# Chunked delta-rule attention with output norm and quantised gated feed-forward

A Trainium2 kernel in raw Bass, and a series of changes to it. Each change is traced through the code, then its result is given.

The kernel walks 16 spans of 256 tokens for two batches, two spans per loop trip, and each engine runs its own instruction stream. TensorE writes dense jobs into four PSUM banks `D[job % 4]` and small 32×32 products into four banks `T`. The Vector engine scales and masks gram matrices and solves a triangular system in `t_prob` for columns below `SPLIT`, Pool solves the remaining columns, and both start from zeros with `beta` on the diagonal. Feed-forward tiles pass through the `fuse` ring: `fuse_tile` on the Vector engine writes a slot, `high_part` on Activation rounds it and `low_part` on Pool stores the remainder. Counting semaphores such as `f_ready`, `fhi_ready`, `flo_ready`, `diag_ready` and `t_ready`, whose targets grow by a fixed amount per span, order all of this.

## The inputs

The reference program's inputs, by name, type and shape:

~~~text
L0_attn_hidden_states: float32 [2, 4096, 512]
L0_attn_Wq: float32 [512, 512]
L0_attn_Wk: float32 [512, 512]
L0_attn_Wv: float32 [512, 512]
L0_attn_Wb: float32 [512, 16]
L0_attn_o_norm_weight: float32 [32]
L0_attn_Wo: float32 [512, 512]
L0_ffn_gate_w: float32 [512, 1536]
L0_ffn_up_w: float32 [512, 1536]
L0_ffn_down_w: float32 [1536, 512]
L0_ffn_gate_scale: float32 [1536]
L0_ffn_up_scale: float32 [1536]
L0_ffn_down_scale: float32 [512]
~~~

## The kernel

This version passes the check below. Parts that the changes do not touch are left out, as marked.

~~~python
import concourse.bass as bass
from concourse import mybir
from contextlib import ExitStack
BATCH, LENGTH, DM = 2, 4096, 512
HEADS, DH = 16, 32
INNER = 1536
P = 128
SPAN_B = 256
SPANS = LENGTH // SPAN_B
TOK = BATCH * SPAN_B
TILES = TOK // P
CHUNK = 32
STEPS = SPAN_B // CHUNK
BC = BATCH * STEPS
QUADS = P // DH
MS = HEADS // QUADS
KT_ = DM // P
IC = INNER // P
LN_EPS = O_EPS = 1e-05
JOB_K, JOB_V, JOB_B, JOB_Q, JOB_WO, JOB_DN = 0, 4, 8, 9, 21, 41
PROJECTIONS = 13
XT_BANKS = [1, 2, 3, 1]
DENSE, XT_FIRST = 49, 4
DONE_XT = 44
TILED = 32
DONE_UW, DONE_CHAIN = 8, 16
V_STEPS, P_STEPS = 99, 57
FUSE_RING = 3
SPLIT = 13
LOW_AT = {18: 4, 20: 5, 23: 6, 26: 7}
OUT_AT = {6: 0, 9: 1, 11: 2, 13: 3}
FUSE_AT = {17: 4, 21: 5, 25: 6, 29: 7}
NEWTONS = 3
def gate_up_job(half):
    return 13 + half if half < 8 else 17 + half
def done_dense(job):
    return job if job < JOB_DN + 3 else DENSE - 1
def delta_block_kernel(nc: bass.Bass, x: bass.AP, wq: bass.AP, wk: bass.AP, wv: bass.AP, wb: bass.AP,
                       onw: bass.AP, wo: bass.AP, gate_w: bass.AP, up_w: bass.AP, down_w: bass.AP,
                       gate_s: bass.AP, up_s: bass.AP, down_s: bass.AP, out: bass.AP):
    F32, F16, BF16, I32 = mybir.dt.float32, mybir.dt.float16, mybir.dt.bfloat16, mybir.dt.int32
    ALU = mybir.AluOpType
    ACT = mybir.ActivationFunctionType
    AX = mybir.AxisListType.X
    x_v = x.rearrange("b (i h p) d -> b i p h d", h=2, p=P)
    out_v = out.rearrange("b (i h p) d -> b i p h d", h=2, p=P)
    ctx = ExitStack()
    with ctx:
        def sb(name, shape, dt=F32):
            return ctx.enter_context(nc.sbuf_tensor(name, shape, dt))
        def sem(name):
            return ctx.enter_context(nc.semaphore(name))
        w_hi = sb("w_hi", [P, KT_, 3 * DM + P], F16)
        w_lo = sb("w_lo", [P, KT_, 3 * DM + P], F16)
        wo_hi = sb("wo_hi", [P, MS, DM], F16)
        wo_lo = sb("wo_lo", [P, MS, DM], F16)
        wgu = sb("wgu", [P, KT_, 2 * INNER], F16)
        wd = sb("wd", [P, IC, DM], BF16)
        xs = sb("xs", [P, 2, TILES, DM])
        xt_hi = sb("xt_hi", [P, KT_, TOK], F16)
        xt_lo = sb("xt_lo", [P, KT_, TOK], F16)
        f_hi = sb("f_hi", [P, IC, TOK], F16)
        f_lo = sb("f_lo", [P, IC, TOK], F16)
        sg = sb("sg", [P, 2, TOK])
        fuse = sb("fuse", [P, FUSE_RING, TOK])
        kpv = sb("kpv", [P, 3, MS * BC * DH])
        qt = sb("qt", [P, MS * BC, DH])
        kq = sb("kq", [P, MS * BC, 2, CHUNK])
        at = sb("at", [P, 2048])
        mt = sb("mt", [P, 2048])
        outer_v = sb("outer_v", [P, 512])
        outer_p = sb("outer_p", [P, 256])
        state = sb("state", [P, BATCH, MS, DH])
        bt = sb("bt", [P, BC, CHUNK])
        tb = sb("tb", [P, MS, BC])
        beta = sb("beta", [P, MS * BC])
        ssk, ssq, sso = (sb(n, [P, MS * BC]) for n in ("ssk", "ssq", "sso"))
        rk, ro, newton = (sb(n, [P, MS * BC]) for n in ("rk", "ro", "newton"))
        q_scale = sb("q_scale", [P, 1])
        stats = sb("stats", [P, TILES, 6])
        mv = sb("mv", [P, TILES, 2])
        var_e = sb("var_e", [P, TILES])
        rstd = sb("rstd", [P, TILES])
        ident = sb("ident", [P, P])
        causal = sb("causal", [P, CHUNK])
        ones = sb("ones", [P, 1])
        neg_half = sb("neg_half", [P, MS * BC])
        pos_half = sb("pos_half", [P, IC])
        gs = sb("gs", [P, IC])
        us = sb("us", [P, IC])
        usf = sb("usf", [P, IC])
        row_inv = sb("row_inv", [P, IC])
        row_fs = sb("row_fs", [P, IC])
        bound = sb("bound", [P, 2 * IC])
        b_a = sb("b_a", [P, IC])
        b_b = sb("b_b", [P, IC])
        ds_row = sb("ds_row", [P, DM])
        onw4 = sb("onw4", [P, 1])
        wb_raw = sb("wb_raw", [P, KT_, HEADS])
        amax = sb("amax", [P, 5])
        amax_all = sb("amax_all", [P, 5])
        amax_e = sb("amax_e", [P, 5])
        w_scale = sb("w_scale", [P, 5])
        w_inv = sb("w_inv", [P, 5])
        D = [ctx.enter_context(nc.psum_tensor(f"D{b}", [P, 512], F32)) for b in range(4)]
        T = [ctx.enter_context(nc.psum_tensor(f"T{b}", [P, 512], F32)) for b in range(4)]
        kt, pt, vt = (kpv[:, i, :].rearrange("p (n d) -> p n d", d=DH) for i in range(3))
        a_nat = at[:, :].rearrange("p (g n s) -> p g n s", g=2, n=32)
        t_prob = at[:, :].rearrange("p (g i c) -> p g i c", g=2, i=CHUNK)
        m_prob = mt[:, :].rearrange("p (g j i) -> p g j i", g=2, j=CHUNK)
        tt = mt[:, :].rearrange("p (n t) -> p n t", t=CHUNK)
        xn = at[:, :].rearrange("p (j d) -> p j d", j=TILES)
        o_hi, o_lo = f_hi[:, IC - MS:, :], f_lo[:, IC - MS:, :]
        kq_flat = kq[:, :, :, :].rearrange("p n a t -> p (n a t)")
        o_t = kq_flat[:, 0:2048].rearrange("p (m n) -> p m n", m=MS)
        o_tok = kq_flat[:, 2048:4096]
        u_v = vt[:, :, :].rearrange("p (m b c) d -> p b c m d", m=MS, b=BATCH)
        ot_v = qt[:, :, :].rearrange("p (m b c) t -> p b c m t", m=MS, b=BATCH)
        sq_acc = f_hi[:, :, :].rearrange("p a b -> p (a b)").bitcast(F32)
        raw = [kq_flat[:, 0:INNER], kq_flat[:, INNER:2 * INNER]]
        magic = [at[:, 0:INNER], mt[:, 0:INNER]]
        vt_flat = vt[:, :, :].rearrange("p n d -> p (n d)")
        dense_done, tiled_done = sem("dense_done"), sem("tiled_done")
        x_loaded, y_stored = sem("x_loaded"), sem("y_stored")
        w_loaded = [sem(f"w_loaded{n}") for n in range(5)]
        small_loaded = sem("small_loaded")
        stage_loaded = [sem(f"stage_loaded{n}") for n in range(2)]
# ... lines 128 to 137 left out
        k_raw, q_raw, v_raw, b_raw = sem("k_raw"), sem("q_raw"), sem("v_raw"), sem("b_raw")
        k_sq, q_sq, tb_ready, v_ready = sem("k_sq"), sem("q_sq"), sem("tb_ready"), sem("v_ready")
        ssk_ready, rk_ready, kq_ready = sem("ssk_ready"), sem("rk_ready"), sem("kq_ready")
        m_ready, zero_ready, diag_ready, t_ready = sem("m_ready"), sem("zero_ready"), sem("diag_ready"), sem("t_ready")
        tt_ready, p_ready = sem("tt_ready"), sem("p_ready")
        u_ready, w_ready, r_ready, s_ready = sem("u_ready"), sem("w_ready"), sem("r_ready"), sem("s_ready")
# ... lines 144 to 149 left out
        def at_span(it, par, per_span, n=0):
            return it * (2 * per_span) + (par * per_span + n)
        block = ctx.enter_context(nc.Block())
        @block.sync
        def _(sp):
# ... lines 155 to 162 left out
            for h in range(QUADS):
                sp.dma_start(onw4[32 * h:32 * h + 32, :], onw.rearrange("(d o) -> d o", o=1), allow_slow_non_contiguous=True).then_inc(small_loaded, 16)
            sp.dma_start(gs[:, :], gate_s.rearrange("(c p) -> p c", p=P), allow_slow_non_contiguous=True).then_inc(small_loaded, 16)
            sp.dma_start(us[:, :], up_s.rearrange("(c p) -> p c", p=P), allow_slow_non_contiguous=True).then_inc(small_loaded, 16)
            sp.dma_start(ds_row[:, :], down_s.partition_broadcast(P)).then_inc(small_loaded, 16)
            for n in range(12):
# ... lines 169 to 180 left out
            def load_x(span, par):
                for b in range(BATCH):
                    sp.dma_start(xs[:, par, 2 * b:2 * b + 2, :], x_v[b, span]).then_inc(x_loaded, 16)
            def store_y(span, par):
                for b in range(BATCH):
                    sp.dma_start(out_v[b, span], xs[:, par, 2 * b:2 * b + 2, :]).then_inc(y_stored, 16)
# ... lines 187 to 205 left out
        def _(pe):
            def quads(out, lhs, rhs, start=True, stop=True):
                for h in range(QUADS):
                    s = slice(32 * h, 32 * h + 32)
                    last = nc.tensor.matmul(out[s], lhs[s], rhs[s], start=start, stop=stop)
                return last
            def transpose_xn(j, bank):
                for k in range(KT_):
                    last = nc.tensor.transpose(D[bank][:, k * P:(k + 1) * P], xn[:, j, k * P:(k + 1) * P], ident[:, :])
                last.then_inc(dense_done, 1)
            def project_out(j, bank):
                n = 0
                for m in range(MS):
                    for o_part, w in ((o_hi, wo_hi), (o_lo, wo_hi), (o_hi, wo_lo)):
                        last = nc.tensor.matmul(D[bank][:, :], o_part[:, m, j * P:(j + 1) * P], w[:, m, :],
                                                start=n == 0, stop=n == 3 * MS - 1)
                        n += 1
                last.then_inc(dense_done, 1)
# ... lines 224 to 236 left out
            def two_spans(it):
                for par in range(2):
                    def since(per_span, n=0):
                        return at_span(it, par, per_span, n)
                    def take(job):
# ... lines 242 to 254 left out
                        else:
                            half = before - (PROJECTIONS if before < JOB_WO else PROJECTIONS + TILES)
                            pe.wait_ge(f_ready if half % 2 else sg_ready, since(IC, half // 2 + 1))
                        return job % 4
                    pe.wait_ge(xt_lo_ready, since(TILES, TILES))
# ... lines 260 to 270 left out
                    def gate_up(half):
                        bank = take(gate_up_job(half))
                        ic, side = divmod(half, 2)
                        c = side * INNER + ic * P
                        for k in range(KT_):
                            nc.tensor.matmul(D[bank][:, :], wgu[:, k, c:c + P], xt_hi[:, k, :], start=k == 0, stop=False)
                            last = nc.tensor.matmul(D[bank][:, :], wgu[:, k, c:c + P], xt_lo[:, k, :],
                                                    start=False, stop=k == KT_ - 1)
                        last.then_inc(dense_done, 1)
                    def gram(g):
                        pe.wait_ge(kq_ready, since(MS, g // 2 + 1))
                        if g < 4:
                            pe.wait_ge(qs_ready if g < 2 else o_ready, since(STEPS))
                        else:
                            pe.wait_ge(p_ready, since(8, g - 3))
                        pe.nop(nofuse=True)
                        for n in range(8):
                            both = kq_flat.rearrange("p (n t) -> p n t", t=2 * CHUNK)[:, 8 * g + n, :]
                            last = quads(T[g % 4][:, 64 * n:64 * n + 64], both[:, 0:CHUNK], both)
                        last.then_inc(tiled_done, 1)
# ... lines 291 to 308 left out
                    def down(j, part):
                        bank = (JOB_DN + j) % 4
                        if j == 0:
                            pe.wait_ge(flo_ready, since(IC, 3 * part + 3))
                        for ic in range(3 * part, 3 * part + 3):
                            nc.tensor.matmul(D[bank][:, :], f_hi[:, ic, j * P:(j + 1) * P], wd[:, ic, :], start=ic == 0, stop=False)
                            last = nc.tensor.matmul(D[bank][:, :], f_lo[:, ic, j * P:(j + 1) * P], wd[:, ic, :],
                                                    start=False, stop=ic == IC - 1)
                        if part == 3:
                            last.then_inc(dense_done, 1)
# ... lines 319 to 358 left out
        def _(act):
            def evacuate_xt(j, bank):
                nc.scalar.activation(xt_hi[:, :, j * P:(j + 1) * P], D[bank][:, :].rearrange("p (k n) -> p k n", k=KT_),
                                     ACT.Copy).then_inc(xt_hi_ready, 1)
# ... lines 363 to 381 left out
            def o_squares(it, par):
                act.wait_ge(otok_ready, at_span(it, par, 1, 1))
                nc.scalar.activation(flat(pt), o_tok, ACT.Square, scale=q_scale[:, :]).then_inc(o_sq, 1)
            def o_high(it, par):
                act.wait_ge(ot_ready, at_span(it, par, 1, 1))
                nc.scalar.activation(o_hi, o_t, ACT.Copy).then_inc(ohi_ready, 1)
            def two_spans(it):
                for par in range(2):
                    def since(per_span, n=0):
                        return at_span(it, par, per_span, n)
                    def full(job):
                        act.wait_ge(dense_done, since(DENSE, XT_FIRST + done_dense(job) + 1))
                        return job % 4
                    o_squares(it, par)
                    act.wait_ge(k_raw, since(MS, MS))
                    nc.scalar.activation(at[:, :], flat(kt), ACT.Square, scale=w_inv[:, 1:2]).then_inc(k_sq, 1)
                    o_high(it, par)
                    act.wait_ge(v_raw, since(MS, MS))
                    nc.scalar.activation(flat(vt), flat(vt), ACT.Silu, scale=w_inv[:, 2:3]).then_inc(v_ready, 1)
                    act.wait_ge(b_raw, since(1, 1))
                    nc.scalar.activation(tb[:, :, :], bt[:, :, 0:MS].rearrange("p c m -> p m c"), ACT.Tanh,
                                         scale=w_inv[:, 3:4]).then_inc(tb_ready, 1)
                    for m in range(MS):
                        act.wait_ge(q_raw, since(MS, m + 1))
                        nc.scalar.activation(flat(pt)[:, m * TOK:(m + 1) * TOK], flat(qt)[:, m * TOK:(m + 1) * TOK],
                                             ACT.Square, scale=w_inv[:, 0:1]).then_inc(q_sq, 1)
                    def high_part(ic):
                        act.wait_ge(f_ready, since(IC, ic + 1))
                        nc.scalar.activation(f_hi[:, ic, :], fuse[:, ic % FUSE_RING, :], ACT.Copy).then_inc(fhi_ready, 1)
                    def silu_gate(ic):
                        bank = full(gate_up_job(2 * ic))
                        nc.scalar.activation(sg[:, ic % 2, :], D[bank][:, :], ACT.Silu,
                                             scale=gs[:, ic:ic + 1]).then_inc(sg_ready, 1)
                        if ic % 8:
                            high_part(ic - 1)
                    def copy_u(g):
                        act.wait_ge(w_ready, since(8, g + 1))
                        nc.scalar.activation(vt[:, 8 * g:8 * g + 8, :],
                                             T[g % 4][:, :].rearrange("p (n a d) -> p n a d", n=8, a=2)[:, :, 1, :],
                                             ACT.Copy).then_inc(u_ready, 1)
                    for ic in range(8):
                        silu_gate(ic)
                    high_part(7)
                    for g in range(8):
                        copy_u(g)
                        if g % 2 == 0:
                            silu_gate(8 + g // 2)
                    high_part(IC - 1)
                    for c in range(STEPS):
                        act.wait_ge(ws_read, since(STEPS, c + 1))
                        nc.scalar.activation(ot_v[:, :, c], T[c % 2][:, :].rearrange("p (b m a t) -> p b m a t", b=BATCH, m=MS, a=2)[:, :, :, 1, :],
                                             ACT.Copy).then_inc(qs_ready, 1)
                        if c == STEPS - 2:
                            for j in range(TILES):
                                act.wait_ge(dense_done, since(DENSE, XT_FIRST + DONE_XT + j + 1))
                                evacuate_xt(j, XT_BANKS[j])
            two_spans(0)
            with act.Fori(1, SPANS // 2) as it:
                two_spans(it)
            o_squares(SPANS // 2, 0)
            o_high(SPANS // 2, 0)
        @block.gpsimd
        def _(pool):
            nc.gpsimd.memset(ident[:, :], 0.0).then_inc(consts, 1)
            pool.wait_ge(consts, 1)
            nc.gpsimd.affine_select(out=ident[:, :], in_=ident[:, :], compare_op=ALU.not_equal, fill=1.0, base=0,
                                    pattern=[[-1, P]], channel_multiplier=1).then_inc(consts, 1)
            nc.gpsimd.memset(neg_half[:, :], -0.5)
            nc.gpsimd.memset(pos_half[:, :], 0.5)
            nc.gpsimd.memset(ones[:, :], 1.0)
            nc.gpsimd.memset(sq_acc, 0.0)
            nc.gpsimd.memset(causal[:, :], 1.0).then_inc(consts, 1)
            pool.wait_ge(consts, 3)
            for h in range(QUADS):
                c = causal[32 * h:32 * h + 32, :]
                nc.gpsimd.affine_select(out=c, in_=c, compare_op=ALU.is_ge, fill=0.0, base=0,
                                        pattern=[[1, CHUNK]], channel_multiplier=-1).then_inc(consts, 1)
                pool.wait_ge(consts, 4 + h)
            pool.wait_ge(var_ready, 1)
            nc.gpsimd.tensor_tensor(rstd[:, :], var_e[:, :], neg_half[:, 0:TILES], ALU.pow).then_inc(rstd_ready, 1)
            pool.wait_ge(amax_ready, 5)
            nc.gpsimd.partition_all_reduce(amax_all[:, :], amax[:, :], P, bass.bass_isa.ReduceOp.absmax).then_inc(amax_summed, 1)
            for n in range(8):
                acc = sq_acc[:, (n % 2) * INNER:(n % 2 + 1) * INNER]
                pool.wait_ge(sq_ready, n + 1)
                if n:
                    pool.wait_ge(sq_added, n)
                nc.gpsimd.tensor_tensor(acc, acc, vt_flat[:, 0:INNER], ALU.add).then_inc(sq_added, 1)
            pool.wait_ge(bound2_ready, 1)
            nc.gpsimd.tensor_tensor(b_b[:, :], b_a[:, :], pos_half[:, :], ALU.pow).then_inc(bound_ready, 1)
            pool.wait_ge(ffn_ready, 1)
            def inverse_root(x, y, step, after_last):
                for n in range(NEWTONS):
                    if n:
                        after_last()
                    step(nc.gpsimd.tensor_tensor(newton[:, :], y, y, ALU.mult))
                    after_last()
                    step(nc.gpsimd.tensor_tensor(newton[:, :], newton[:, :], x, ALU.mult))
                    after_last()
                    step(nc.gpsimd.tensor_scalar(newton[:, :], newton[:, :], -0.5, 1.5, ALU.mult, ALU.add))
                    after_last()
                    last = nc.gpsimd.tensor_tensor(y, y, newton[:, :], ALU.mult)
                    if n < NEWTONS - 1:
                        step(last)
                return last
            def o_norm(it, par, step, after_last):
                pool.wait_ge(sso_ready, at_span(it, par, 1, 1))
                inverse_root(sso[:, :], ro[:, :], step, after_last).then_inc(ro_ready, 1)
            def o_low(it, par):
                pool.wait_ge(ohi_ready, at_span(it, par, 1, 1))
                nc.gpsimd.tensor_tensor(o_lo, o_t, o_hi, ALU.subtract).then_inc(olo_ready, 1)
            def two_spans(it):
                for par in range(2):
                    def since(per_span, n=0):
                        return at_span(it, par, per_span, n)
                    steps = [0]
                    def step(ins):
                        ins.then_inc(p_step, 1)
                        steps[0] += 1
                    def after_last():
                        pool.wait_ge(p_step, since(P_STEPS, steps[0]))
                        pool.nop(nofuse=True)
                    o_norm(it, par, step, after_last)
                    pool.wait_ge(ssk_ready, since(1, 1))
                    inverse_root(ssk[:, :], rk[:, :], step, after_last).then_inc(rk_ready, 1)
                    o_low(it, par)
                    def low_part(ic):
                        pool.wait_ge(fhi_ready, since(IC, ic + 1))
                        pool.nop(nofuse=True)
                        nc.gpsimd.tensor_tensor(f_lo[:, ic, :], fuse[:, ic % FUSE_RING, :], f_hi[:, ic, :],
                                                ALU.subtract).then_inc(flo_ready, 1)
                    for ic in range(3):
                        low_part(ic)
                    pool.wait_ge(m_ready, since(2, 1))
                    pool.nop(nofuse=True)
                    nc.gpsimd.memset(at[:, 0:1024], 0.0).then_inc(zero_ready, 1)
                    low_part(3)
                    pool.wait_ge(diag_ready, since(1, 1))
                    pool.nop(nofuse=True)
                    for j in range(SPLIT, CHUNK - 1):
                        rows, cols = CHUNK - 1 - j, j + 1 - SPLIT
                        shape = [P, 2, rows, cols]
                        tmp = outer_p[:, 0:2 * rows * cols].rearrange("p (g i c) -> p g i c", g=2, c=cols)
                        if j > SPLIT:
                            after_last()
                        step(nc.gpsimd.tensor_tensor(tmp, m_prob[:, :, j, j + 1:].unsqueeze(3).to_broadcast(shape),
                                                     t_prob[:, :, j, SPLIT:j + 1].unsqueeze(2).to_broadcast(shape), ALU.mult))
                        after_last()
                        rest = t_prob[:, :, j + 1:, SPLIT:j + 1]
                        ins = nc.gpsimd.tensor_tensor(rest, rest, tmp, ALU.subtract)
                        if j < CHUNK - 2:
                            step(ins)
                        else:
                            ins.then_inc(t_ready, 1)
                        if j in LOW_AT:
                            low_part(LOW_AT[j])
                    for ic in range(8, IC):
                        low_part(ic)
                    assert steps[0] == P_STEPS, steps
                    def add_down(j):
                        pool.wait_ge(dn_ready, since(TILES, j + 1))
                        pool.nop(nofuse=True)
                        nc.gpsimd.tensor_tensor(xs[:, par, j, :], xs[:, par, j, :], fuse[:, j % 2, :], ALU.add).then_inc(acc_ready, 1)
                    pool.wait_ge(var_ready, since(1, 2))
                    nc.gpsimd.tensor_tensor(rstd[:, :], var_e[:, :], neg_half[:, 0:TILES], ALU.pow).then_inc(rstd_ready, 1)
                    for j in range(TILES):
                        add_down(j)
            two_spans(0)
            with pool.Fori(1, SPANS // 2) as it:
                two_spans(it)
            count = [0]
            def last_step(ins):
                ins.then_inc(p_step, 1)
                count[0] += 1
            def after_last():
                pool.wait_ge(p_step, P_STEPS * SPANS + count[0])
            o_norm(SPANS // 2, 0, last_step, after_last)
            o_low(SPANS // 2, 0)
        @block.vector
        def _(dve):
            def layer_norm_stats(j, par):
                return nc.vector.bn_stats(stats[:, j, :], xs[:, par, j, :])
            def layer_norm_apply(j, par):
                return nc.vector.tensor_scalar(xn[:, j, :], xs[:, par, j, :], mv[:, j, 0:1], rstd[:, j:j + 1],
                                               ALU.subtract, ALU.mult)
            def low_xt(j, bank):
                nc.vector.tensor_tensor(xt_lo[:, :, j * P:(j + 1) * P], D[bank][:, :].rearrange("p (k n) -> p k n", k=KT_),
                                        xt_hi[:, :, j * P:(j + 1) * P], ALU.subtract).then_inc(xt_lo_ready, 1)
            done = [0]
            def one(ins):
                ins.then_inc(set_v, 1)
                done[0] += 1
                dve.wait_ge(set_v, done[0])
# ... lines 575 to 592 left out
            for n, src in enumerate((flat(qt), flat(kt), flat(vt), wb_raw[:, :, :].rearrange("p k c -> p (k c)"), flat(pt))):
                dve.wait_ge(w_loaded[n], 16)
                nc.vector.tensor_reduce(amax[:, n:n + 1], src, AX, ALU.max, apply_absolute_value=True).then_inc(amax_ready, 1)
            dve.wait_ge(amax_summed, 1)
            one(nc.vector.tensor_scalar(amax_all[:, :], amax_all[:, :], 2.0 ** -100, None, ALU.max))
# ... lines 598 to 607 left out
            for k in range(KT_):
                ins = nc.vector.scalar_tensor_tensor(wb_out(w_lo)[:, k], wb_in[:, k], w_scale[:, 3:4], wb_out(w_hi)[:, k],
                                                     ALU.mult, ALU.subtract)
            ins.then_inc(proj_ready, 1)
            for n, src in enumerate((qt, kt, vt)):
                dve.wait_ge(hi_ready, n + 1)
# ... lines 614 to 620 left out
            def round_piece(n):
                w, c = raw[n % 2], magic[n % 2]
                dve.wait_ge(stage_loaded[n % 2], 16 * (n // 2 + 1))
                one(nc.vector.tensor_scalar(c.bitcast(I32), w.bitcast(I32), 0x7F800000, None, ALU.bitwise_and))
                one(nc.vector.tensor_scalar(c, c, 2.0 ** -6, 1.5 * 2.0 ** 20, ALU.max, ALU.mult))
                one(nc.vector.tensor_tensor(w, w, c, ALU.add))
                return w, c
# ... lines 628 to 643 left out
            for n in range(8, 12):
                w, c = round_piece(n)
                one(nc.vector.tensor_tensor(w, w, c, ALU.subtract))
                for i in range(3):
                    ic = 3 * (n - 8) + i
                    ins = nc.vector.tensor_scalar(wd[:, ic, :], w[:, i * DM:(i + 1) * DM], row_inv[:, ic:ic + 1], None, ALU.mult)
                ins.then_inc(wd_ready, 1)
                dve.wait_ge(wd_ready, n - 7)
            one(nc.vector.memset(state[:, :, :, :], 0.0))
# ... lines 653 to 658 left out
            def o_by_token(it, par):
                dve.wait_ge(o_ready, at_span(it, par, STEPS))
                nc.vector.transpose(o_tok, flat(qt)).then_inc(otok_ready, 1)
            def root_guess(x, y):
                return nc.vector.tensor_scalar(y.bitcast(I32), x.bitcast(I32), -0.5, float(0x5F3759DF), ALU.mult, ALU.add)
            def o_sums(it, par, after, step):
                dve.wait_ge(o_sq, at_span(it, par, 1, 1))
                after(step(nc.vector.tensor_reduce(sso[:, :], pt[:, :, :], AX, ALU.add)))
                after(step(nc.vector.scalar_tensor_tensor(sso[:, :], sso[:, :], 1.0 / DH, ssq[:, :], ALU.mult, ALU.add)))
                root_guess(sso[:, :], ro[:, :]).then_inc(sso_ready, 1)
            def o_scale(it, par, step):
                dve.wait_ge(ro_ready, at_span(it, par, 1, 1))
                o3 = o_tok.rearrange("p (n d) -> p n d", d=DH)
                return step(nc.vector.scalar_tensor_tensor(o3, o3, q_scale[:, :], per_token(ro), ALU.mult, ALU.mult))
            def two_spans(it):
                for par in range(2):
                    def since(per_span, n=0):
                        return at_span(it, par, per_span, n)
                    steps = [0]
                    def step(ins):
                        ins.then_inc(v_step, 1)
                        steps[0] += 1
                        return steps[0]
                    def after(n):
                        dve.wait_ge(v_step, since(V_STEPS, n))
                    def full(job):
                        dve.wait_ge(dense_done, since(DENSE, XT_FIRST + done_dense(job) + 1))
                        return job % 4
                    def group(t, m):
                        return flat(t)[:, m * TOK:(m + 1) * TOK]
                    def to_tokens(job, dst, ready):
                        bank = full(job)
                        nc.vector.transpose(dst, D[bank][:, :]).then_inc(ready, 1)
                    def to_width(m, side):
                        src = (kt, qt)[side]
                        ins = nc.vector.transpose(kq[:, m * BC:(m + 1) * BC, side, :], group(src, m).rearrange("p (n d) -> p n d", d=DH))
                        if side:
                            ins.then_inc(kq_ready, 1)
                    def q_sum(m):
                        dve.wait_ge(q_sq, since(MS, m + 1))
                        step(nc.vector.tensor_reduce(ssq[:, m * BC:(m + 1) * BC], pt[:, m * BC:(m + 1) * BC, :], AX, ALU.add))
                    o_by_token(it, par)
# ... lines 701 to 723 left out
                    dve.wait_ge(tb_ready, since(1, 1))
                    step(nc.vector.tensor_scalar(beta[:, :], tb[:, :, :].rearrange("p m c -> p (m c)"), 0.5, 0.5, ALU.mult, ALU.add))
                    for m in range(MS):
                        to_tokens(JOB_Q + m, group(qt, m), q_raw)
                        dve.wait_ge(q_raw, since(MS, m + 1))
                        to_width(m, 1)
                        if m:
                            q_sum(m - 1)
                    q_sum(MS - 1)
                    after(steps[0])
                    step(nc.vector.tensor_scalar(ssq[:, :], ssq[:, :], 1e-24, O_EPS, ALU.max, ALU.mult))
                    def fuse_tile(ic):
                        bank = full(gate_up_job(2 * ic + 1))
                        dve.wait_ge(sg_ready, since(IC, ic + 1))
                        dve.wait_ge(flo_ready, since(IC, max(0, ic + 1 - FUSE_RING)))
                        nc.vector.scalar_tensor_tensor(fuse[:, ic % FUSE_RING, :], D[bank][:, :], usf[:, ic:ic + 1], sg[:, ic % 2, :],
                                                       ALU.mult, ALU.mult).then_inc(f_ready, 1)
                    def read_gram(g):
                        dve.wait_ge(tiled_done, since(TILED, g + 1))
                        both = T[g % 4][:, :].rearrange("p (n a t) -> p n a t", n=8, a=2)
                        n0 = 8 * (g % 4)
                        step(nc.vector.tensor_tensor(a_nat[:, g // 4, n0:n0 + 8, :], both[:, :, 0, :],
                                                     beta[:, 8 * g:8 * g + 8].unsqueeze(2).to_broadcast([P, 8, CHUNK]), ALU.mult))
                        nc.vector.tensor_tensor(pt[:, 8 * g:8 * g + 8, :], both[:, :, 1, :],
                                                causal[:, :].unsqueeze(1).to_broadcast([P, 8, CHUNK]), ALU.mult).then_inc(p_ready, 1)
                    def by_problem(s):
                        after(steps[0])
                        nc.vector.transpose(m_prob[:, s], a_nat[:, s].rearrange("p n j -> p j n")).then_inc(m_ready, 1)
                    def solve_step(j):
                        rows, cols = CHUNK - 1 - j, min(j + 1, SPLIT)
                        shape = [P, 2, rows, cols]
                        tmp = outer_v[:, 0:2 * rows * cols].rearrange("p (g i c) -> p g i c", g=2, c=cols)
                        after(steps[0])
                        n = step(nc.vector.tensor_tensor(tmp, m_prob[:, :, j, j + 1:].unsqueeze(3).to_broadcast(shape),
                                                         t_prob[:, :, j, 0:cols].unsqueeze(2).to_broadcast(shape), ALU.mult))
                        after(n)
                        rest = t_prob[:, :, j + 1:, 0:cols]
                        step(nc.vector.tensor_tensor(rest, rest, tmp, ALU.subtract))
                    def t_transposed(s):
                        nc.vector.transpose(tt[:, 32 * s:32 * s + 32, :].rearrange("p n t -> p t n"), t_prob[:, s]).then_inc(tt_ready, 1)
                    def add_out(j):
                        bank = full(JOB_WO + j)
                        y = xs[:, 1 - par, j, :]
                        nc.vector.scalar_tensor_tensor(y, D[bank][:, :], w_inv[:, 4:5], y, ALU.mult, ALU.add).then_inc(wo_added, 1)
                    for g in range(8):
                        read_gram(g)
                        if g == 4:
                            by_problem(0)
                        if g in (2, 4, 6):
                            fuse_tile(g // 2 - 1)
                    by_problem(1)
                    dve.wait_ge(m_ready, since(2, 2))
                    n = step(nc.vector.memset(at[:, 1024:2048], 0.0))
                    after(n)
                    dve.wait_ge(zero_ready, since(1, 1))
                    for s in range(2):
                        ins = nc.vector.transpose(at[:, 1024 * s:1024 * (s + 1):CHUNK + 1], beta[:, 32 * s:32 * s + 32])
                    ins.then_inc(diag_ready, 1)
                    fuse_tile(3)
                    dve.wait_ge(acc_ready, since(TILES, 0))
                    dve.wait_ge(diag_ready, since(1, 1))
                    for j in range(CHUNK - 1):
                        solve_step(j)
                        if j in OUT_AT:
                            add_out(OUT_AT[j])
                        if j in FUSE_AT:
                            fuse_tile(FUSE_AT[j])
                    after(steps[0])
                    dve.wait_ge(t_ready, since(1, 1))
                    t_transposed(0)
                    t_transposed(1)
                    for g in range(8):
                        dve.wait_ge(tiled_done, since(TILED, DONE_UW + g + 1))
                        nc.vector.transpose(kq[:, 8 * g:8 * g + 8, 0, :],
                                            T[g % 4][:, :].rearrange("p (n a d) -> p n a d", n=8, a=2)[:, :, 0, :]).then_inc(w_ready, 1)
                        if g in (2, 4, 6):
                            fuse_tile(7 + g // 2)
                    fuse_tile(IC - 1)
                    def read_down(j):
                        bank = full(JOB_DN + j)
                        if j == 0:
                            dve.wait_ge(flo_ready, since(IC, IC))
                        dve.wait_ge(acc_ready, since(TILES, max(0, j - 1)))
                        nc.vector.tensor_tensor(fuse[:, j % 2, :], D[bank][:, :], ds_row[:, :], ALU.mult).then_inc(dn_ready, 1)
                    for c in range(STEPS):
                        halves = lambda bank: bank[:, :].rearrange("p (b m a t) -> p b m a t", b=BATCH, m=MS, a=2)
                        blocks = lambda tmp: tmp[:, 0:256].rearrange("p (b m t) -> p b m t", b=BATCH, m=MS)
                        dve.wait_ge(tiled_done, since(TILED, DONE_CHAIN + 2 * c + 1))
                        nc.vector.transpose(blocks(outer_v), halves(T[c % 2])[:, :, :, 0, :]).then_inc(ws_read, 1)
                        if c == 0:
                            dve.wait_ge(u_ready, since(8, 8))
                        dve.wait_ge(ws_read, since(STEPS, c + 1))
                        u = u_v[:, :, c]
                        nc.vector.tensor_tensor(u, u, blocks(outer_v), ALU.subtract).then_inc(r_ready, 1)
                        if c == 0:
                            dve.wait_ge(x_loaded, since(32, 64))
                            dve.nop(nofuse=True)
                            step(layer_norm_stats(0, 1 - par))
                            step(layer_norm_stats(1, 1 - par))
# ... lines 823 to 855 left out
            count = [0]
            def last_step(ins):
                ins.then_inc(v_step, 1)
                count[0] += 1
                return count[0]
            def last_after(n):
                dve.wait_ge(v_step, V_STEPS * SPANS + n)
            o_sums(SPANS // 2, 0, last_after, last_step)
            last_after(o_scale(SPANS // 2, 0, last_step))
# ... lines 865 to 870 left out
_INS = ['L0_attn_hidden_states', 'L0_attn_Wq', 'L0_attn_Wk', 'L0_attn_Wv', 'L0_attn_Wb', 'L0_attn_o_norm_weight',
        'L0_attn_Wo', 'L0_ffn_gate_w', 'L0_ffn_up_w', 'L0_ffn_down_w', 'L0_ffn_gate_scale', 'L0_ffn_up_scale',
        'L0_ffn_down_scale']
def kernel(**inputs):
# ... lines 875 to 880 left out
    for name in _INS:
        a = _np.ascontiguousarray(inputs[name])
        arrays[f"in_{name}_dram"] = a
        args.append(nc.dram_tensor(f"in_{name}_dram", a.shape, _mybir.dt.from_np(a.dtype), kind="ExternalInput").ap())
    out = nc.dram_tensor("out_0_dram", (BATCH, LENGTH, DM), _mybir.dt.float32, kind="ExternalOutput").ap()
# ... lines 886 to 889 left out
~~~

## The check

Each version is built for the chip and then run in the instruction-level simulator with its race detector on. The run must end, and the outputs must be finite and agree with the reference within bounds. A version can fail by a data race (a PSUM bank conflict among them), a semaphore race, a deadlock, NaN or inf, wrong values, a read of memory that it has not written, or a refusal by the build. The simulator fills memory that was never written with NaN and refuses most reads of bytes that still belong to an earlier tile.

## Change 1, to the kernel above

~~~diff
--- before.py
+++ after.py
@@ -24,12 +24,12 @@
 DONE_XT = 44
 TILED = 32
 DONE_UW, DONE_CHAIN = 8, 16
-V_STEPS, P_STEPS = 99, 57
-FUSE_RING = 3
-SPLIT = 13
-LOW_AT = {18: 4, 20: 5, 23: 6, 26: 7}
-OUT_AT = {6: 0, 9: 1, 11: 2, 13: 3}
-FUSE_AT = {17: 4, 21: 5, 25: 6, 29: 7}
+V_STEPS, P_STEPS = 98, 61
+FUSE_RING = 4
+SPLIT = 11
+LOW_FIRST = 3
+OUT_AT = {7: 0, 9: 1, 11: 2, 14: 3}
+FUSE_AT = {3: 3, 18: 4, 22: 5, 26: 6, 30: 7}
 NEWTONS = 3
 def gate_up_job(half):
     return 13 + half if half < 8 else 17 + half
@@ -105,8 +105,9 @@
         D = [ctx.enter_context(nc.psum_tensor(f"D{b}", [P, 512], F32)) for b in range(4)]
         T = [ctx.enter_context(nc.psum_tensor(f"T{b}", [P, 512], F32)) for b in range(4)]
         kt, pt, vt = (kpv[:, i, :].rearrange("p (n d) -> p n d", d=DH) for i in range(3))
+        t_flat = qt[:, :, :].rearrange("p n d -> p (n d)")
         a_nat = at[:, :].rearrange("p (g n s) -> p g n s", g=2, n=32)
-        t_prob = at[:, :].rearrange("p (g i c) -> p g i c", g=2, i=CHUNK)
+        t_prob = t_flat.rearrange("p (g i c) -> p g i c", g=2, i=CHUNK)
         m_prob = mt[:, :].rearrange("p (g j i) -> p g j i", g=2, j=CHUNK)
         tt = mt[:, :].rearrange("p (n t) -> p n t", t=CHUNK)
         xn = at[:, :].rearrange("p (j d) -> p j d", j=TILES)
@@ -510,13 +511,14 @@
                         pool.nop(nofuse=True)
                         nc.gpsimd.tensor_tensor(f_lo[:, ic, :], fuse[:, ic % FUSE_RING, :], f_hi[:, ic, :],
                                                 ALU.subtract).then_inc(flo_ready, 1)
-                    for ic in range(3):
+                    pool.wait_ge(q_sq, since(MS, MS))
+                    pool.wait_ge(kq_ready, since(MS, MS))
+                    pool.nop(nofuse=True)
+                    nc.gpsimd.memset(t_flat, 0.0).then_inc(zero_ready, 1)
+                    for ic in range(LOW_FIRST):
                         low_part(ic)
-                    pool.wait_ge(m_ready, since(2, 1))
-                    pool.nop(nofuse=True)
-                    nc.gpsimd.memset(at[:, 0:1024], 0.0).then_inc(zero_ready, 1)
-                    low_part(3)
                     pool.wait_ge(diag_ready, since(1, 1))
+                    pool.wait_ge(m_ready, since(2, 2))
                     pool.nop(nofuse=True)
                     for j in range(SPLIT, CHUNK - 1):
                         rows, cols = CHUNK - 1 - j, j + 1 - SPLIT
@@ -533,9 +535,7 @@
                             step(ins)
                         else:
                             ins.then_inc(t_ready, 1)
-                        if j in LOW_AT:
-                            low_part(LOW_AT[j])
-                    for ic in range(8, IC):
+                    for ic in range(LOW_FIRST, IC):
                         low_part(ic)
                     assert steps[0] == P_STEPS, steps
                     def add_down(j):
@@ -767,19 +767,17 @@
                         nc.vector.scalar_tensor_tensor(y, D[bank][:, :], w_inv[:, 4:5], y, ALU.mult, ALU.add).then_inc(wo_added, 1)
                     for g in range(8):
                         read_gram(g)
+                        if g == 3:
+                            dve.wait_ge(zero_ready, since(1, 1))
+                            for s in range(2):
+                                ins = nc.vector.transpose(t_flat[:, 1024 * s:1024 * (s + 1):CHUNK + 1], beta[:, 32 * s:32 * s + 32])
+                            ins.then_inc(diag_ready, 1)
                         if g == 4:
                             by_problem(0)
                         if g in (2, 4, 6):
                             fuse_tile(g // 2 - 1)
                     by_problem(1)
                     dve.wait_ge(m_ready, since(2, 2))
-                    n = step(nc.vector.memset(at[:, 1024:2048], 0.0))
-                    after(n)
-                    dve.wait_ge(zero_ready, since(1, 1))
-                    for s in range(2):
-                        ins = nc.vector.transpose(at[:, 1024 * s:1024 * (s + 1):CHUNK + 1], beta[:, 32 * s:32 * s + 32])
-                    ins.then_inc(diag_ready, 1)
-                    fuse_tile(3)
                     dve.wait_ge(acc_ready, since(TILES, 0))
                     dve.wait_ge(diag_ready, since(1, 1))
                     for j in range(CHUNK - 1):
~~~

The change places `t_prob` in the storage of `qt`, moves zeroing and diagonal writes earlier, sets `SPLIT` to 11 and `FUSE_RING` to 4, and runs the later `low_part` calls after the Pool solve. Two things are to be checked: whether every earlier reader of `qt` finishes before the memset of `t_flat`, and whether each `flo_ready` wait in `fuse_tile` can be met without a cycle.

`qt` is filled by `to_tokens(JOB_Q + m, group(qt, m), q_raw)`. Its readers are `to_width(m, 1)`, whose transpose carries `kq_ready`, and four `ACT.Square` instructions that carry `q_sq`. The previous span's reader, `o_by_token`, raises `otok_ready`, which `o_squares` awaits ahead of those squares. Pool clears `t_flat` after `since(MS, MS)` on both semaphores, 4 of 4 each, so every reader has finished. The diagonal awaits `zero_ready`, and both solves await `diag_ready`.

With four slots `fuse_tile(ic)` needs `ic - 3` low parts, so tiles 3 to 7 need 0 to 4. Pool issues three before its solve, which covers tile 6. Tile 7, at `j = 30`, needs `low_part(3)`, which follows Pool's solve. Beyond its own `p_step`, that solve awaits only `diag_ready` and `m_ready`, both raised before the Vector solve. Its `fhi_ready` 4 follows `fuse_tile(3)` at `j = 3` and `silu_gate(4)`, whose bank `add_out(0)` reads at `j = 7`. No wait leads back to `j = 30`. Tiles 8 to 11 need 5 to 8, and low parts 4 to 7 follow high parts that all precede `copy_u(0)`. The solves' scratch peaks at 462 of 512 and 220 of 256 columns, and Pool counts 22 + 39 = 61 steps.

Verdict: it passes the check.

Result: the version passed the check.

## Change 2, to the kernel above

~~~diff
--- before.py
+++ after.py
@@ -24,10 +24,10 @@
 DONE_XT = 44
 TILED = 32
 DONE_UW, DONE_CHAIN = 8, 16
-V_STEPS, P_STEPS = 99, 57
+V_STEPS, P_STEPS = 99, 63
 FUSE_RING = 3
-SPLIT = 13
-LOW_AT = {18: 4, 20: 5, 23: 6, 26: 7}
+SPLIT = 10
+LOW_AT = {14: 4, 18: 5, 22: 6, 27: 7}
 OUT_AT = {6: 0, 9: 1, 11: 2, 13: 3}
 FUSE_AT = {17: 4, 21: 5, 25: 6, 29: 7}
 NEWTONS = 3
@@ -68,7 +68,7 @@
         kq = sb("kq", [P, MS * BC, 2, CHUNK])
         at = sb("at", [P, 2048])
         mt = sb("mt", [P, 2048])
-        outer_v = sb("outer_v", [P, 512])
+        outer_v = sb("outer_v", [P, 480])
         outer_p = sb("outer_p", [P, 256])
         state = sb("state", [P, BATCH, MS, DH])
         bt = sb("bt", [P, BC, CHUNK])
~~~

The change lowers `SPLIT` to 10, moving solve columns from the Vector engine to Pool, with new `P_STEPS` and `LOW_AT` values and a 480-column `outer_v`. Two things are to be checked: whether every `tmp` of both solves fits `outer_v` and `outer_p`, and whether each `low_part` inside the Pool solve waits only on `fhi_ready` counts reachable before `t_ready`.

`solve_step` takes 2·(31 − j)·min(j + 1, 10) columns of `outer_v`. The largest is at `j = 9`, 2·22·10 = 440 of 480, and `blocks` takes 256. Pool takes 2·(31 − j)·(j − 9) columns of `outer_p`, largest at `j = 20`, 2·11·11 = 242 of 256. The Vector engine updates columns 0 to 9 of `t_prob` and Pool columns from 10, so they stay disjoint. Two `inverse_root` calls count 11 steps each and 21 solve columns count 41, which makes 63, equal to `P_STEPS`.

Inside the Pool solve, `low_part(4)` to `low_part(7)` wait for `fhi_ready` 5 to 8. Activation issues those high parts in `silu_gate(5)` to `silu_gate(7)` and in `high_part(7)`, all ahead of `copy_u(0)`. They need `fuse_tile(4)` to `fuse_tile(7)`, at Vector steps 17, 21, 25 and 29, which need 2, 3, 4 and 5 low parts. Four are issued before the Pool solve. The fifth is `low_part(4)` at Pool step 14, which needs tile 4 and `silu_gate(5)`, whose bank `add_out(2)` reads at Vector step 11. The Vector engine awaits `t_ready` only after its loop, so every count is reached.

Verdict: it passes the check.

Result: the version passed the check.

## Change 3, on top of change 2

~~~diff
--- before.py
+++ after.py
@@ -412,7 +412,7 @@
                         bank = full(gate_up_job(2 * ic))
                         nc.scalar.activation(sg[:, ic % 2, :], D[bank][:, :], ACT.Silu,
                                              scale=gs[:, ic:ic + 1]).then_inc(sg_ready, 1)
-                        if ic % 8:
+                        if ic:
                             high_part(ic - 1)
                     def copy_u(g):
                         act.wait_ge(w_ready, since(8, g + 1))
@@ -421,7 +421,6 @@
                                              ACT.Copy).then_inc(u_ready, 1)
                     for ic in range(8):
                         silu_gate(ic)
-                    high_part(7)
                     for g in range(8):
                         copy_u(g)
                         if g % 2 == 0:
~~~

The change drops the separate `high_part(7)` after the first eight `silu_gate` calls and lets `silu_gate(8)` issue it instead. Two things are to be checked: whether `high_part` still runs once for each `ic`, in order, in every span, and whether the `fhi_ready` count that `low_part(7)` awaits can be reached without first needing `t_ready` or `w_ready`.

Within a span `silu_gate(ic)` now issues `high_part(ic - 1)` for `ic` from 1 to 11, which covers parts 0 to 10, and `high_part(IC - 1)` adds part 11. That is twelve calls in ascending order, one per `ic`, so the counts per span are kept. What moves is part 7: `silu_gate(8)` stands after `copy_u(0)` in the loop over `g`.

The first eight gates raise `fhi_ready` to 7. Activation then reaches `copy_u(0)`, which awaits `w_ready` 1. The Trainium skill, on its page "PSUM — Partial Sum Buffer", says the ScalarE queue is strict FIFO, so `high_part(7)` cannot pass it. `w_ready` is raised by Vector transposes that stand behind `dve.wait_ge(t_ready, since(1, 1))`. `t_ready` is raised by Pool's final subtraction at `j = 30`. Pool stops earlier, because `LOW_AT` places `low_part(7)` at `j = 27`, where it awaits `fhi_ready` 8 with 7 given. The eighth increment belongs to `high_part(7)`, behind `copy_u(0)`. The circle closes in the first span, and no engine can advance it.

Verdict: it deadlocks.

Result: the version deadlocked.

~~~text
DeadlockException: Deadlock detected!
simulate(): machine quiescent with 22 timeline(s) still parked — deadlock:
  core 0 I-101: parked on SemWait { wait: SyncWait { sync_type: semaphore, id: 162, ant_name: Some("wo_added"), wait_mode: sem_ge_reg, wait_value: None, wait_reg: Some("SP_tmp_98") }, receive_overhead_ns: 0 }
  core 0 I-7249: parked on SemWait { wait: SyncWait { sync_type: semaphore, id: 150, ant_name: Some("w_ready"), wait_mode: sem_ge_imm, wait_value: Some(1), wait_reg: None }, receive_overhead_ns: 8 }
  core 0 I-7251: parked on DeviceAcquire { device: Engine { engine: Activation, component: WAIT_STAGE }, role: OTHER, parts: DeviceParts { mask: 65535, mode: 0 } }
  core 0 I-7253: parked on DeviceAcquire { device: Engine { engine: Activation, component: WAIT_STAGE }, role: OTHER, parts: DeviceParts { mask: 65535, mode: 0 } }
[cut]
~~~
